# A change to a kernel

A Trainium2 kernel in raw Bass. Each change is traced through the code before it is run; then its result is given, and at the end why.

## The inputs

From the reference program:

~~~python
kernel_name = 'mk_seq_postln_d1_jaxref_r8_310f0e'
~~~

The reference program's inputs, by name, type and shape:

~~~text
L0_attn_x: float32 [16, 512, 128]
L0_attn_Wq: float32 [128, 128]
L0_attn_Wk: float32 [128, 128]
L0_attn_Wv: float32 [128, 128]
L0_attn_Wo: float32 [128, 128]
L0_attn_G1: float32 [128, 8]
L0_attn_G2: float32 [8, 128]
L0_attn_gamma: float32 [128]
L0_attn_beta: float32 [128]
L0_attn_theta: float32 [16, 1, 8]
L0_ffn_router_w: float32 [8, 128]
L0_ffn_rg: float32 [8, 128, 512]
L0_ffn_ru: float32 [8, 128, 512]
L0_ffn_rd: float32 [8, 512, 128]
L0_ffn_sg: float32 [128, 1024]
L0_ffn_su: float32 [128, 1024]
L0_ffn_sd: float32 [1024, 128]
~~~

## The kernel

This version passes the check below. Parts that the changes do not touch are left out, as marked.

~~~python
import concourse.bass as bass
from concourse import mybir
from contextlib import ExitStack
f32 = mybir.dt.float32
f32r = mybir.dt.float32r
bf16 = mybir.dt.bfloat16
i32 = mybir.dt.int32
u32 = mybir.dt.uint32
ALU = mybir.AluOpType
ACT = mybir.ActivationFunctionType
AX = mybir.AxisListType
P = 128
D = 128
B, S = 16, 512
NC = S // P
T = 64
# ... lines 17 to 29 left out
GROUPS = [(0, 4), (4, 4), (8, 2)]
# ... lines 31 to 36 left out
def build(nc, x, wqk, wvg, g1t, g2, wo, gamma, beta, theta, rwt, rg, ru, rd, sg, su, sd, out):
# ... lines 38 to 40 left out
    with ctx:
        def sb(name, shape, dt=f32):
            return ctx.enter_context(nc.sbuf_tensor(name, shape, dt))
        def sem(name):
            return ctx.enter_context(nc.semaphore(name))
# ... lines 46 to 50 left out
        causal = sb("causal", [P, T])
        before = sb("before", [P, P], bf16)
# ... lines 53 to 65 left out
        COARSE, FINE = S // 32, 32
        PARTS = 2 * (COARSE + FINE)
        table = sb("table", [P, 2, S])
# ... lines 69 to 75 left out
        wvg_hi, wvg_lo = we_hi[:, 1, 1, 0:2 * D], we_lo[:, 1, 1, 0:2 * D]
# ... lines 77 to 79 left out
        xhi = xgT_hi[:, 1, 0:2 * S].rearrange("p (i n) -> p i n", i=2)
        xlo = xgT_lo[:, 1, 0:2 * S].rearrange("p (i n) -> p i n", i=2)
        sq = sb("sq", [P, 2, S])
        QT = sb("QT", [P, 2, 2, 2, 2 * P])
        KT = sb("KT", [P, 2, 2, S])
# ... lines 85 to 91 stand in the diff
        shift_by, turns, sines = (steps[:, 2 * PARTS * i:2 * PARTS * (i + 1)].rearrange("p (i a) -> p i a", i=2) for i in range(3))
        angle = steps[:, 6 * PARTS:7 * PARTS]
        oT = sb("oT", [P, 2, S])
        th = sb("th", [P, 2, S])
        wvg_s = th[:, 1, 0:2 * D]
# ... lines 97 to 102 left out
        x1T = sb("x1T", [P, S])
# ... lines 104 to 118 left out
        seen = sb("seen", [P, 8], bf16)
# ... lines 120 to 140 left out
        ye = flat(VP)[:, 0:2 * CT * D].rearrange("p (e j d) -> p e j d", e=2, j=CT)
        wraw = flat(QT).rearrange("p (e g n) -> p e g n", e=2, g=2)
        wd = flat(KT)[:, 0:2 * FR].rearrange("p (e f d) -> p e f d", e=2, f=FR // P)
        with nc.sbuf_tensor("hidden_rounded", [P, FS // P, S], f32r) as place:
            hs_hi = place[:]
        he = sb("he", [P, 2, FR // P, S])
        sraw = [flat(he)[:, FS * i:FS * (i + 1)] for i in range(3)]
        hs = flat(he).rearrange("p (f n) -> p f n", n=S)
        hs_lo = [part[:, S * k:S * (k + 1)] for part in (flat(we_hi[:, 0]), flat(we_lo[:, 0]), xgT_hi[:, 0], xgT_lo[:, 0]) for k in (0, 1)]
        ac = q_space[:, 0:NB * NC * P].rearrange("p (i c d) -> p i c d", i=NB, c=NC)
# ... lines 151 to 159 left out
        EB2 = ctx.enter_context(nc.psum_tensor("energy_banks", [P, 2, 512], f32))
        EG2 = ctx.enter_context(nc.psum_tensor("energy_and_gate_banks", [P, 2, 512], f32))
        banks = [ctx.enter_context(nc.psum_tensor(f"bank{i}", [P, 512], f32)) for i in range(4)]
        PB, OB, SBK, GB, UB = banks[0:2], EG2[:, 0], banks[2], EG2[:, 1], banks[3]
        AV2 = EB2[:, :, 4 * T:8 * T]
        EB = [EB2[:, 0], EB2[:, 1], GB, UB]
        ld_w = sem("weights_loaded"); ld_q = sem("wqk_loaded"); ld_g = sem("wv_g1_g2_loaded"); ld_t = sem("theta_loaded"); z_vp = sem("values_cleared"); z_qm = sem("q_by_head_cleared"); ld_x = sem("x_loaded"); c_pool = sem("pool_constants"); c_id = sem("identity")
        c_dve = sem("dve_constants"); c_sin = sem("table_ready"); c_g = sem("g1g2_product"); a_wq = sem("wqk_hi_ready"); v_wq = sem("wqk_lo_ready"); v_ang = sem("angles_ready"); a_g = sem("g1g2_copied"); a_wvg = sem("wvg_hi_ready"); v_wvg = sem("wvg_lo_ready"); a_bf = sem("before_ready"); c_warm = sem("act_table_warm")
# ... lines 168 to 174 left out
        pe_av = sem("attention_out")
# ... lines 176 to 181 left out
        pe_dn = sem("shared_down")
        a_hh = sem("hidden_hi"); v_hl = sem("hidden_lo"); a_dT = sem("down_copied"); pe_dT = sem("down_turned_back")
# ... lines 184 to 189 stand in the diff
        v_x1 = sem("x1_ready"); v_lg = sem("logits_copied"); v_rt = sem("route_steps"); v_M = sem("choices_ready")
        v_gap = sem("gap_ready"); v_slot = sem("slots_ready"); v_pos = sem("positions_read")
# ... lines 192 to 207 left out
        def need(eng, s, value):
            if value > 0:
                eng.wait_ge(s, value)
# ... lines 211 to 227 left out
        def q_by_head(eng, par, g2, h, loaded):
            rows = slice(16 * h, 16 * h + 16)
            eng.dma_start(QM[rows, g2, h % 2].rearrange("p t c n -> p (t c n)"),
                          QT[rows, par, g2].rearrange("p t n -> p (t n)")).then_inc(loaded, 16)
# ... lines 232 to 248 left out
            return 8 * b + ((-1, 1) if b == B - 1 else (-1, 3))[k]
        def normed_by_act(b):
# ... lines 251 to 256 stand in the diff
            return within(f, 3, DIRECT + 2)
        def no_ffn(b):
            return DIRECT + 2 <= b < B
        def input_bank(n):
            return (UB if n == 1 else PB[0])[:]
        def position_bank(b):
            if no_ffn(b):
                return (UB[:] if b < B - 1 else PB[1])[:, 0:8 * NC]
# ... lines 265 to 285 left out
        def _(sp):
# ... lines 287 to 290 left out
            for dst, src in [(g1t_s, g1t), (g2_s, g2), (wvg_s[:, 0:D], wvg)]:
                sp.dma_start(dst, src).then_inc(ld_g, 16)
            for dst, src in [(bet[:], beta.rearrange("(o d) -> o d", o=1).broadcast_to([P, D])), (wo_s[:], wo), (rwt_s[:], rwt),
                             (gam[:], gamma.rearrange("(o d) -> o d", o=1).broadcast_to([P, D]))]:
                sp.dma_start(dst, src).then_inc(ld_w, 16)
# ... lines 296 to 304 left out
                sp.dma_start(wraw[:, par, 1], ru[e]).then_inc(e_ld, 16)
                sp.dma_start(wd[:, par], rd[e].rearrange("(f p) d -> p f d", p=P)).then_inc(e_ld, 16)
# ... lines 307 to 313 stand in the diff
                    need(sp, g_xb, b + 1)
                    sp.dma_start(xin[:, par], x_v[b + 2]).then_inc(ld_x, 16)
# ... lines 316 to 325 left out
                def double(f, fp, i):
                    need(sp, a_silu, 4 * f + 2 * i + 2)
                    need(sp, pe_av, 4 * (f - 1))
# ... lines 329 to 332 left out
                    for g2 in (0, 1):
                        rows = sq[P // 2 * g2:P // 2 * (g2 + 1), i]
                        for t2 in (0, 1):
                            if i == 0:
                                sp.dma_start(QT[t2::2, fp, :, g2], rows.rearrange("p (t n) -> p t n", t=2)).then_inc(once_ld[0], 16)
                            else:
                                sp.dma_start(KT[t2::2, fp, g2], rows).then_inc(once_ld[1], 16)
# ... lines 340 to 350 left out
                if within(b, -1, 14):
                    if b == -1:
                        sp.wait_ge(z_qm, 1)
                    need(sp, v_qk, 4 * b + 6)
                    for g2 in (0, 1):
# ... lines 356 to 361 stand in the diff
                    load_weights(0, 0)
                    keep_sum(SPARE, DIRECT)
# ... lines 364 to 413 left out
        def _(gp):
# ... lines 415 to 437 left out
            for n, rows in ((13, slice(0, T)), (14, slice(T, P))):
                gp.wait_ge(c_pool, n)
                g.affine_select(out=causal[rows], in_=causal[rows], compare_op=ALU.is_ge, fill=0.0, base=0,
                                pattern=[[1, T]], channel_multiplier=-1).then_inc(c_pool, 1)
# ... lines 442 to 444 left out
            for n, rows in ((16, slice(0, T)), (17, slice(T, P))):
                hm = headmask[rows].rearrange("p t (h j) -> p t h j", h=4)
# ... lines 447 to 449 left out
            for n, rows in ((18, slice(0, T)), (19, slice(T, P))):
                hm = headmask[rows].rearrange("p t (h j) -> p t h j", h=4)
# ... lines 452 to 455 left out
            g.iota(x1[:, 0, :, D], [[1, NC]], base=-2 * S, channel_multiplier=NC,
                   allow_small_or_imprecise_dtypes=True).then_inc(c_pool, 1)
            g.iota(x1[:, 1, :, D], [[1, NC]], base=-S, channel_multiplier=NC,
# ... lines 459 to 463 left out
            g.tensor_tensor(by_copy(wqk_lo), raw_by_copy, by_copy(wqk_hi.bitcast(f32)), ALU.subtract).then_inc(v_wq, 1)
# ... lines 465 to 472 stand in the diff
                for h in range(4, 8):
# ... lines 474 to 479 stand in the diff
                    need(gp, v_ve, 2 * n - 1)
# ... lines 481 to 484 left out
                def split_shared(i):
# ... lines 486 to 488 left out
                    g.tensor_tensor(lo, sraw[i], hi.bitcast(f32), ALU.subtract).then_inc(s_w, 1)
# ... lines 490 to 494 left out
                def dispatch(n, js):
# ... lines 496 to 500 left out
                    for j in js:
                        if n == B - 1 and j == 4:
                            first_rstd(B)
                        g.indirect_dma_start(out=xg_d, out_offset=bass.IndirectOffsetOnAxis(ap=slot[:, n % 2, j:j + 1], axis=0),
                                             in_=x1[:, n % 2, j % NC, :], in_offset=None, bounds_check=SLOTS - 1,
# ... lines 506 to 511 stand in the diff
                    need(gp, pe_E, 8 * b + 2)
# ... lines 513 to 515 left out
                    need(gp, pe_av, 4 * b + 1)
                    fill(4 * b - 3)
                    first_rstd(b)
                    need(gp, pe_av, 4 * b + 2)
                    fill(4 * b - 2)
                    need(gp, pe_av, 4 * b + 3)
                    fill(4 * b - 1)
                if 3 <= b < DIRECT + 2:
                    q = shared_turn(b)
                    need(gp, pe_av, 4 * b + 1)
# ... lines 526 to 528 left out
                    need(gp, pe_av, 4 * b + 2)
# ... lines 530 to 535 left out
                    need(gp, pe_av, 4 * b + 3)
# ... lines 537 to 541 left out
                elif b == DIRECT + 2:
                    need(gp, pe_av, 4 * b + 1)
# ... lines 544 to 547 left out
                    need(gp, pe_av, 4 * b + 2)
# ... lines 549 to 551 left out
                    need(gp, pe_av, 4 * b + 3)
# ... lines 553 to 608 left out
            def split(k, kp):
                for i in (0, 1):
# ... lines 611 to 613 left out
                    g.tensor_tensor(we_lo[:, kp, i], wraw[:, kp, i], we_hi[:, kp, i].bitcast(f32),
                                    ALU.subtract).then_inc(e_w, 1)
# ... lines 616 to 618 left out
            def step(e, par):
# ... lines 620 to 623 left out
                for n, (t0, cnt) in enumerate(GROUPS):
                    need(gp, e_y, 3 * e + n + 1)
                    for t in range(t0, t0 + cnt):
                        g.indirect_dma_start(out=sum_d, out_offset=bass.IndirectOffsetOnAxis(ap=goal_i[:, par, t:t + 1], axis=0),
# ... lines 628 to 640 left out
        def _(act):
            a = nc.scalar
            act.dma_start(theta_s[1::2], theta.rearrange("(h t d) i -> t h d i", t=2, d=HD)[1]).then_inc(ld_t, 16)
            act.wait_ge(c_pool, 1)
# ... lines 645 to 651 stand in the diff
            def silu(f, par, i):
                if projected_once(f):
# ... lines 654 to 656 left out
                    a.activation(sq[:, i], PB[i][:], ACT.Silu).then_inc(a_silu, 2)
# ... lines 658 to 664 left out
                a.activation(sq[:, i % 2], PB[i % 2][:], ACT.Silu).then_inc(a_silu, 1)
            def copy_out(b, c, par):
                need(act, pe_av, 4 * b + c + 1)
                need(act, pe_wo, b - 1)
                a.activation(oT[:, par, P * c:P * (c + 1)].rearrange("p (s n) -> p s n", s=2), AV2[:, :, T * c:T * (c + 1)],
                             ACT.Copy).then_inc(a_out, 1)
# ... lines 671 to 679 stand in the diff
                a.activation(dst, src, ACT.Tanh, scale=0.5).then_inc(a_th, 1)
            def shared_silu(b, f, q=None):
# ... lines 682 to 687 left out
            def hidden_hi(b, f, q=None):
                q = shared_turn(b) if q is None else q
                if q is not None:
# ... lines 691 to 694 left out
                    a.activation(hs_hi[:, f], sf[:, n % SF], ACT.Copy).then_inc(a_hh, 1)
            def copy_down(q):
                need(act, pe_dn, q + 1)
                need(act, pe_dT, q)
                a.activation(down_T(q), UB[:], ACT.Copy).then_inc(a_dT, 1)
# ... lines 700 to 711 left out
            def step(b, par):
                f, fp = b + 1, 1 - par
                front, core = within(b, -1, 14), within(b, 0, B - 1)
                def input_hi(n=f):
                    need(act, pe_xT, n + 1)
                    need(act, pe_vg, 2 * n)
                    a.activation(xhi[:, 0], input_bank(n), ACT.Copy).then_inc(a_xhi, 1)
                def rows_turned():
                    need(act, pe_x1T, b - 1)
                    a.activation(x1T[:], PB[1][:], ACT.Copy).then_inc(a_x1T, 1)
                def rows_hi():
                    need(act, a_x1T, b - 1)
                    a.activation(xhi[:, 1], x1T[:], ACT.Copy).then_inc(a_x1h, 1)
                def keys_by_token():
                    for i in (0, 1):
                        need(act, pe_kt, 2 * f + i + 1)
                        need(act, pe_S, NS * (f - 1))
                        a.activation(Kt[:, fp, 2 * i:2 * i + 2], PB[i][:].rearrange("p (c n) -> p c n", c=2),
                                     ACT.Copy).then_inc(a_kt, 1)
                def opening():
                    input_hi()
                    clear(q_space[:, 0:16 * P], 16 * P).then_inc(z_qm, 1)
                    act.wait_ge(v_ang, 1)
                    a.activation(sines[:], sines[:], ACT.Sin).then_inc(c_sin, 1)
                    act.wait_ge(ld_g, 3 * 16)
# ... lines 737 to 757 stand in the diff
                    copy_out(b, 0, par)
                    if b > 0:
                        silu(f, fp, 1)
                    silu(f, fp, 2)
                    copy_out(b, 1, par)
                    silu(f, fp, 3)
# ... lines 764 to 770 stand in the diff
                    keys_by_token()
                def with_feed_forward():
                    if b == 2:
                        input_hi()
# ... lines 775 to 780 stand in the diff
                        if shared_turn(b - 1) is not None:
# ... lines 782 to 787 stand in the diff
                    copy_out(b, 0, par)
                    shared_silu(b, 0)
# ... lines 790 to 812 left out
                def with_spare_pairs():
                    s0, s1 = spare_turn(b, 0), spare_turn(b, 1)
# ... lines 815 to 823 stand in the diff
                    silu(f, fp, 0)
                    if b == DIRECT + 2:
# ... lines 826 to 853 left out
                    second_choice(b, par)
                    if b == DIRECT + 2:
# ... lines 856 to 861 stand in the diff
                    copy_out(b, 0, par)
                    shared_silu(b, s1, SPARE)
# ... lines 864 to 870 left out
                elif b < 2:
                    first_blocks()
                elif b < DIRECT + 2:
                    with_feed_forward()
                elif b < B - 1:
                    with_spare_pairs()
                else:
                    last_block()
# ... lines 879 to 887 stand in the diff
                need(act, pe_gt, n + 1)
                need(act, v_h, n - 1)
                if r == RELOADED and f == 0:
                    need(act, v_hl, 8 * RELOADED)
                a.activation(sf[:, f % 2], (GB[:], EB2[:, 0])[f % 2], ACT.Silu).then_inc(a_sf, 1)
# ... lines 893 to 896 left out
            a.activation(xhi[:, 1], OB[:], ACT.Copy).then_inc(a_x1h, 1)
# ... lines 898 to 900 left out
            a.activation(x1T[:], PB[1][:], ACT.Copy).then_inc(a_x1T, 1)
# ... lines 902 to 907 left out
            a.activation(x1T[:], PB[1][:], ACT.Copy).then_inc(a_x1T, 1)
            act.wait_ge(pe_again, 2)
            act.wait_ge(pe_up, 8 * AGAIN)
            a.activation(xhi[:, 1], OB[:], ACT.Copy).then_inc(a_x1h, 1)
# ... lines 912 to 914 left out
            def split_late(r, n):
                need(act, m_x1T, n)
                a.activation(x1T[:], PB[1][:], ACT.Copy).then_inc(m_a, 1)
                need(act, m_a, n)
                need(act, pe_up, 8 * r)
                a.activation(xhi[:, 1], x1T[:], ACT.Copy).then_inc(a_x1h, 1)
            def step(e, par):
                def split(k, kp, groups):
                    for i in groups:
# ... lines 924 to 927 left out
                        a.activation(xgT_hi[:, kp, P * t0:P * (t0 + n)], PB[(3 * kp + i) % 2][:, 0:P * n],
                                     ACT.Copy).then_inc(e_hi, 1)
# ... lines 930 to 950 left out
            def group(g):
# ... lines 952 to 958 left out
                def shared_silu(f):
                    need(act, pe_gt, 8 * r + f + 1)
                    need(act, v_h, 8 * r + f - 1)
                    a.activation(sf[:, f % 2], (GB[:], EB2[:, 0])[f % 2], ACT.Silu).then_inc(a_sf, 1)
# ... lines 963 to 982 left out
        def _(dve):
# ... lines 984 to 986 left out
            def link(ins):
                n_c[0] += 1
                ins.then_inc(c_dve, 1)
# ... lines 990 to 1010 left out
            v.tensor_tensor(xlo[:, 0], PB[0][:], xhi[:, 0].bitcast(f32), ALU.subtract).then_inc(v_xlo, 1)
# ... lines 1012 to 1035 left out
            def mask(b, par, c):
                if within(b, 0, B - 1):
                    need(dve, pe_av, 4 * b + c - 1)
                    for i in (0, 1):
                        need(dve, pe_E, 8 * b + 2 * c + i + 1)
                        v.tensor_tensor(EM[:, c % 2, i].rearrange("p (r h) n -> p r h n", r=2),
                                        (EG2, EB2)[i][:, :, 0:4 * T].rearrange("p r (h n) -> p r h n", h=4),
                                        causal[:].unsqueeze(1).unsqueeze(1).broadcast_to([P, 2, 4, T]), ALU.mult).then_inc(v_mask, 1)
# ... lines 1044 to 1049 left out
            def shared_add(q, rows, bank=UB):
# ... lines 1051 to 1057 left out
                v.tensor_tensor(xs[:, q % 2], rows, bank[:].rearrange("p (c d) -> p c d", c=NC), ALU.add).then_inc(v_xs, 1)
# ... lines 1059 to 1065 left out
            def hidden_lo(b, f, q=None):
                q = shared_turn(b) if q is None else q
                if q is not None:
                    n = 8 * q + f
                    need(dve, a_hh, n + 1)
                    v.tensor_tensor(hs_lo[f], sf[:, n % SF], hs_hi[:, f].bitcast(f32), ALU.subtract).then_inc(v_hl, 1)
            def moments(src, dst, n, s_bn, s_ag):
                for c in range(NC):
                    v.bn_stats(st[:, c], src[:, c]).then_inc(s_bn, 1)
# ... lines 1075 to 1078 left out
            def scale_x1(b, buf):
# ... lines 1080 to 1082 left out
                for c in range(0 if normed_by_act(b) else NC):
                    v.tensor_scalar(x1[:, buf, c, 0:D], s1[:, c], mv2[:, c, 0:1], rr[:, buf, 0, c:c + 1],
                                    ALU.subtract, ALU.mult).then_inc(v_x1, 1)
                v.tensor_scalar(x1[:, buf, :, D], x1[:, buf, :, D], 2.0 * S, None, ALU.add).then_inc(v_tok, 1)
# ... lines 1087 to 1130 left out
            def copy_logits(b):
                need(dve, pe_lg, b - 1)
                v.tensor_copy(lg[:].rearrange("p c e -> p (c e)"), PB[1][:, 0:8 * NC]).then_inc(v_lg, 1)
# ... lines 1134 to 1141 left out
            def choices(b, par):
                R = 9 * (b - 2)
                v.tensor_tensor(gap[:], m8[:, :, 0], m8[:, :, 1], ALU.subtract).then_inc(v_rt, 1)
# ... lines 1145 to 1172 left out
            def step(b, par):
# ... lines 1174 to 1176 left out
                def input_lo(n=f):
                    need(dve, a_xhi, n + 1)
                    need(dve, pe_vg, 2 * n)
                    v.tensor_tensor(xlo[:, 0], input_bank(n), xhi[:, 0].bitcast(f32), ALU.subtract).then_inc(v_xlo, 1)
                def rows_of_block_lo():
                    need(dve, a_x1h, b - 1)
                    v.tensor_tensor(xlo[:, 1], x1T[:], xhi[:, 1].bitcast(f32), ALU.subtract).then_inc(v_x1l, 1)
# ... lines 1184 to 1385 left out
            def spread_hidden(r, f):
# ... lines 1387 to 1391 left out
                v.tensor_tensor(hs[:, f], sf[:, f % 2], (UB[:], EB2[:, 1])[f % 2], ALU.mult).then_inc(v_h, 1)
            def rows_lo(r):
                need(dve, a_x1h, r + 1)
                v.tensor_tensor(xlo[:, 1], OB[:], xhi[:, 1].bitcast(f32), ALU.subtract).then_inc(v_x1l, 1)
# ... lines 1396 to 1429 left out
            def split_late(n, r):
                need(dve, a_x1h, r + 1)
                v.tensor_tensor(xlo[:, 1], x1T[:], xhi[:, 1].bitcast(f32), ALU.subtract).then_inc(v_x1l, 1)
            def step(e, par):
# ... lines 1434 to 1446 left out
                def split(k, kp, groups):
                    for i in groups:
# ... lines 1449 to 1452 left out
                        cols = slice(P * t0, P * (t0 + n))
                        v.tensor_tensor(xgT_lo[:, kp, cols], PB[(3 * kp + i) % 2][:, 0:P * n],
                                        xgT_hi[:, kp, cols].bitcast(f32), ALU.subtract).then_inc(e_lo, 1)
# ... lines 1456 to 1466 left out
                def rows(n):
# ... lines 1468 to 1490 left out
            def group(g):
# ... lines 1492 to 1510 left out
                def hidden(f):
# ... lines 1512 to 1516 left out
                    v.tensor_tensor(hs[:, f], sf[:, f % 2], (UB[:], EB2[:, 1])[f % 2], ALU.mult).then_inc(v_h, 1)
# ... lines 1518 to 1574 left out
        def _(pe):
# ... lines 1576 to 1581 left out
            def project(f, i):
# ... lines 1583 to 1598 left out
                elif i == 2:
# ... lines 1600 to 1604 left out
                cols = slice(P * i, P * (i + 1))
                if once:
                    cols = slice(2 * P * i, 2 * P * (i + 1), 2)
                    three(PB[bank][:], wqk_hi[:, cols], wqk_lo[:, cols], xhi[:, 0], xlo[:, 0]).then_inc(pe_qk, 2)
                    return
                three(PB[bank][:], wqk_hi[:, cols], wqk_lo[:, cols], xhi[:, 0], xlo[:, 0]).then_inc(pe_qk, 1)
            def down_by_column(q, parts):
                for f in parts:
# ... lines 1613 to 1617 left out
                    ins = t.matmul(UB[:], sd_lo[:, f], hs_hi[:, f], start=False, stop=(f == 7))
                    if f == 7:
                        ins.then_inc(pe_dn, 1)
            def down_back(q, bank):
                need(pe, a_dT, q + 1)
                for c in range(NC):
                    ins = t.transpose(bank[:, P * c:P * (c + 1)], down_T(q)[:, P * c:P * (c + 1)], ident[:])
                ins.then_inc(pe_dT, 1)
            def from_states(b, par, c):
# ... lines 1627 to 1629 left out
                cols = slice(T * c, T * (c + 1))
                for crossed in (1, 0):
                    for s in (0, 1):
                        k, j = 2 * c + s, (s + crossed) % 2
                        rows = slice(T * j, T * j + T)
                        for half in (0, 1):
                            if k > 0:
                                o = T * half + 32 * j
                                ins = t.matmul(AV2[o:o + 32, s, cols], SM[rows, k - 1, 32 * half:32 * half + 32],
                                               QT[rows, par, c // 2, half, P * (c % 2) + T * s:P * (c % 2) + T * (s + 1)],
                                               start=True, stop=False)
                    if crossed:
# ... lines 1642 to 1656 stand in the diff
                front, core = within(b, -1, 14), within(b, 0, B - 1)
                back, route = within(b, 1, B), within(b, 2, B + 1)
                def energies(c):
# ... lines 1660 to 1663 left out
                        if b == 0:
                            need(pe, g_q0[c // 2], P // 2)
# ... lines 1666 to 1677 stand in the diff
                                    ins.then_inc(pe_E, 1)
                def state(c, i):
# ... lines 1680 to 1682 left out
                    if k == 0:
                        need(pe, a_kt, 2 * b + 2)
                        need(pe, a_v, 4 * b + 4)
# ... lines 1686 to 1688 left out
                    tok = slice(T * i, T * (i + 1))
                    for half in (0, 1):
                        for j in range(4):
                            ins = t.matmul(SBK[32 * j:32 * j + 32, 32 * half:32 * half + 32],
                                           Kt[tok, par, c, P * half + 32 * j:P * half + 32 * j + 32],
                                           v_rows(par, c, half, j // 2, tok), start=(k == 0 and half == 0), stop=True,
                                           skip_group_check=True)
                    ins.then_inc(pe_S, 1)
                def shared_gate(f, q=None):
                    q = shared_turn(b) if q is None else q
                    n = 8 * q + f
                    ff = slice(P * f, P * (f + 1))
# ... lines 1701 to 1706 left out
                    elif f in (0, 1, 3, 6):
# ... lines 1708 to 1710 left out
                def shared_up(f, q=None):
                    q = shared_turn(b) if q is None else q
                    n = 8 * q + f
                    ff = slice(P * f, P * (f + 1))
# ... lines 1715 to 1723 left out
                def states_and_out(c):
                    if c > 0 and core:
                        from_states(b, par, c - 1)
                    elif c == 0 and back:
# ... lines 1728 to 1734 left out
                    elif c == 0 and back:
# ... lines 1736 to 1740 left out
                def input_turned(n=f):
# ... lines 1742 to 1744 left out
                    for c in range(NC):
                        ins = t.transpose(input_bank(n)[:, P * c:P * (c + 1)], xin[:, n % 2, c], ident[:])
                    ins.then_inc(pe_xT, 1)
                def values_projected(i):
                    need(pe, a_silu, 4 * f + 4 if projected_once(f) else 4 * f + 3 + i)
# ... lines 1750 to 1756 stand in the diff
                    ins.then_inc(pe_vg, 1)
                def keys_turned():
                    need(pe, v_qk, 4 * f + 4)
                    for i in (0, 1):
                        need(pe, a_v, 4 * f + 2 * i + 2)
                        need(pe, a_th, 2 * f + i + 1)
                        for c in (0, 1):
                            for half in (0, 1):
                                ins = t.transpose(PB[i][:, 256 * c + P * half:256 * c + P * half + P],
                                                  KT[:, fp, half, P * (2 * i + c):P * (2 * i + c + 1)], ident[:])
                        ins.then_inc(pe_kt, 1)
                def opening():
                    input_turned()
                    pe.wait_ge(ld_g, 3 * 16)
                    t.matmul(PB[1][:, 0:D], g1t_s, g2_s, start=True, stop=True).then_inc(c_g, 1)
# ... lines 1772 to 1923 left out
            def turn_x1(b, par):
# ... lines 1925 to 1931 left out
                for c in range(NC):
                    ins = t.transpose(PB[1][:, P * c:P * (c + 1)], x1[:, par, c, 0:D], ident[:])
                ins.then_inc(pe_x1T, 1)
            def project_out(b):
# ... lines 1936 to 1940 left out
                for c in range(NC):
                    ins = t.matmul(PB[0][:, P * c:P * (c + 1)], oT[:, (b - 1) % 2, P * c:P * (c + 1)], wo_s[:],
                                   start=True, stop=True)
                ins.then_inc(pe_wo, 1)
            def logits(b):
                need(pe, a_x1T, b - 1)
                need(pe, a_silu, 4 * last(b + 1) + (0 if shared_turn(b) is not None else 2))
                for c in range(NC):
                    ins = t.matmul(PB[1][:, 8 * c:8 * c + 8], x1T[:, P * c:P * (c + 1)], rwt_s[:], start=True, stop=True)
                ins.then_inc(pe_lg, 1)
# ... lines 1951 to 1965 left out
            def three_r(dst, tok):
                t.matmul(dst, xhi[:, 0, tok], wvg_hi, start=True, stop=False)
# ... lines 1968 to 1975 stand in the diff
                ff = slice(P * f, P * (f + 1))
# ... lines 1977 to 1982 left out
                three((GB[:], EB2[:, 0])[f % 2], ws_hi[:, 0, ff], ws_lo[:, 0, ff], xhi[:, 1], xlo[:, 1]).then_inc(pe_gt, 1)
# ... lines 1984 to 1989 left out
                three((UB[:], EB2[:, 1])[f % 2], ws_hi[:, 1, ff], ws_lo[:, 1, ff], xhi[:, 1], xlo[:, 1]).then_inc(pe_up, 1)
            def spread_down(r, cs):
                need(pe, v_h, 8 * r + 7)
                need(pe, sd_ld, 16)
                for c in cs:
                    for f in range(8):
                        if c == 0 and f == 7:
                            need(pe, v_h, 8 * (r + 1))
                        ins = t.matmul(UB[:, P * c:P * (c + 1)], hs[:, f, P * c:P * (c + 1)], sd_s[:, f],
                                       start=(f == 0), stop=(f == 7))
                if NC - 1 in cs:
                    ins.then_inc(pe_dn, 1)
            def turn_again(k, rows):
                need(pe, a_x1h, RELOADED + k)
                need(pe, v_x1l, RELOADED + k)
                for c in range(NC):
                    ins = t.transpose(OB[:, P * c:P * (c + 1)], rows[:, c, 0:D], ident[:])
                ins.then_inc(pe_again, 1)
# ... lines 2008 to 2034 left out
            def turn_late(n):
                need(pe, m_x1[1 - n % 2], 16 * ((n + 1) // 2 + 1))
                for c in range(NC):
                    ins = t.transpose(PB[1][:, P * c:P * (c + 1)], x1t[:, 1 - n % 2, c], ident[:])
                ins.then_inc(m_x1T, 1)
            def step(e, par):
                def turn_rows(k, kp, groups):
                    need(pe, e_ldx, 16 * (k + 1))
                    for i in groups:
# ... lines 2044 to 2046 left out
                        for c in range(n):
                            ins = t.transpose(PB[bank][:, P * c:P * (c + 1)], xg[:, kp, t0 + c, 0:D], ident[:])
                        ins.then_inc(e_xT, 1)
                def gate_up(n):
                    cols = slice(P * GROUPS[n][0], P * (GROUPS[n][0] + GROUPS[n][1]))
# ... lines 2052 to 2055 left out
                    for f in range(4):
                        need(pe, e_h, 12 * e + 4 * n + f - 1)
                        ff = slice(P * f, P * (f + 1))
                        for gu in (0, 1):
                            if e == 0 and n == 0 and f == 1 and gu == 1:
                                pe.wait_ge(v_xs, EARLY)
                            three(EB[2 * gu + f % 2][:, 0:w], we_hi[:, par, gu, ff], we_lo[:, par, gu, ff],
                                  xgT_hi[:, par, cols], xgT_lo[:, par, cols]).then_inc((e_gt, e_gu)[gu], 1)
                def down(n):
# ... lines 2065 to 2067 left out
                    for c in range(GROUPS[n][1]):
                        for f in range(4):
                            ins = t.matmul((OB, SBK)[hp][:, P * c:P * (c + 1)], he[:, hp, f, P * c:P * (c + 1)],
                                           wd[:, par, f], start=(f == 0), stop=(f == 3))
                    ins.then_inc(e_dn, 1)
# ... lines 2073 to 2091 left out
            def group(g):
# ... lines 2093 to 2097 left out
                for f in range(8):
# ... lines 2099 to 2101 left out
                    three((GB[:], EB2[:, 0])[f % 2], ws_hi[:, 0, ff], ws_lo[:, 0, ff], xhi[:, 1], xlo[:, 1]).then_inc(pe_gt, 1)
# ... lines 2103 to 2105 left out
                    three((UB[:], EB2[:, 1])[f % 2], ws_hi[:, 1, ff], ws_lo[:, 1, ff], xhi[:, 1], xlo[:, 1]).then_inc(pe_up, 1)
# ... lines 2107 to 2109 left out
                for c in range(NC):
                    bank = GB if g == LATE - 1 and c > 1 else UB
                    for f in range(8):
                        if c == 0 and f == 7:
                            need(pe, v_h, 8 * (r + 1))
                        ins = t.matmul(bank[:, P * c:P * (c + 1)], hs[:, f, P * c:P * (c + 1)], sd_s[:, f],
                                       start=(f == 0), stop=(f == 7))
                    if g == LATE - 1 and c == 1:
                        ins.then_inc(m_half, 1)
                ins.then_inc(pe_dn, 1)
# ... lines 2120 to 2143 left out
~~~

## The check

Each version is built for the chip and then run in the instruction-level simulator with its race detector on. The run must end, and the outputs must be finite and agree with the reference within bounds. A version can fail by a data race, a semaphore race, a deadlock, NaN or inf, wrong values, a read of memory that it has not written, or a refusal by the build. The simulator fills memory that was never written with NaN and refuses most reads of bytes that still belong to an earlier tile. The race detector takes semaphore waits and drains, with what follows from them, as order. Queue order serves between TensorE's matmuls and transposes, except in the row-tile case below; on another engine it does not order a compute instruction's write after an earlier compute instruction's read, whatever the distance. It also counts as data races, when nothing orders them, two engines on one PSUM bank and 32-partition quadrant, reads included; two matmuls from different row tiles of one tiling mode into one bank and quadrant; and two Pool instructions in which different Q7 cores both read or both write the same 16 partitions, the cores being counted from each operand's start partition. A wait on an engine's compute instruction covers its earlier compute instructions. Most reads of SBUF or PSUM bytes last written under another tensor's name are refused, padding included.

## Change 1, to the kernel above

~~~diff
--- before.py
+++ after.py
@@ -85,7 +85,9 @@
         q_space = sb("QM", [P, 8 * S])
         QM = q_space[:, 0:4 * S].rearrange("p (g h t c n) -> p g h t c n", g=2, t=2, c=2, h=2)
         Kt = sb("Kt", [P, 2, NC, 256])
-        VP = sb("VP", [P, 2, NC, 512])
+        VP = sb("VP", [P, 2, 2, NC, 256])
+        VN = q_space[:, 4 * S:6 * S].rearrange("p (b c n) -> p b c n", b=2, c=NC)
+        VS = q_space[:, 6 * S:8 * S].rearrange("p (c n) -> p c n", c=NC)
         EM = sb("EM", [P, 2, 2, 8, T])
         SM = sb("SM", [P, NS, 128])
         steps = SM[:].rearrange("p k n -> p (k n)")
@@ -184,6 +186,7 @@
         a_x1h = sem("x1hi_ready"); v_x1l = sem("x1lo_ready"); a_sf = sem("shared_silu"); v_h = sem("shared_hidden"); v_xs = sem("shared_added")
         pe_pos = sem("positions")
         a_xhi = sem("xhi_ready"); a_silu = sem("silu_ready"); a_v = sem("v_ready"); a_th = sem("gate_ready")
+        a_vs = sem("values_staged"); g_vp = sem("values_by_pair"); vp_in = sem("values_moved"); z_vs = sem("staging_cleared")
         a_kt = sem("kt_ready"); a_out = sem("out_copied"); a_x1T = sem("x1T_ready"); a_tw = sem("route_tanh")
         v_xlo = sem("xlo_ready"); v_qk = sem("qk_turned"); v_mask = sem("energies_masked"); v_S = sem("state_masked")
         v_y = sem("gated"); v_bn = sem("stats"); v_ag = sem("moments"); v_lm = sem("means_negated"); v_ve = sem("variance_eps"); v_ln = sem("ln_steps")
@@ -251,6 +254,16 @@
             return shared_turn(b) is not None
         def normed_before(b):
             return min(max(b - 2, 0), DIRECT)
+        def by_pair(v, rows, upper, t2=None):
+            w = v[rows]
+            steps = [[40, 4]] if not upper else [[40, 2]]
+            return bass.AP(tensor=w.tensor, offset=w.offset + (16 + 48 * t2 if upper else 0), ap=[list(w.ap[0]), [128, 2 * NC], *steps, [1, 8]])
+        def heads(par, rows, upper, t2=None):
+            w = VN[rows, par]
+            steps = [[48, 2]] if not upper else []
+            return bass.AP(tensor=w.tensor, offset=w.offset + (16 + 16 * t2 if upper else 0), ap=[list(w.ap[0]), [64, 2 * NC], *steps, [1, 16]])
+        def groups_swapped(w):
+            return w[:, 0:D].rearrange("p (t j n) -> p j t n", t=2, j=2)
         def by_copy(w):
             return w.rearrange("p (h d t) -> p h t d", t=2, d=HD)
         def projected_once(f):
@@ -307,7 +320,15 @@
             def load_rows(e, par):
                 sp.dma_start(xg[:, par], xg_r[e]).then_inc(e_ldx, 16)
             xg_r = xg_d.rearrange("(e p j) d -> e p j d", e=E, p=P)
+            def move_values(b, par):
+                need(sp, a_vs, 3 * (b + 1))
+                need(sp, pe_av, 4 * (b - 1))
+                need(sp, z_vp, min(b, 1) + 1)
+                sp.dma_start(VP[T:P, par, 0], VS[0:T]).then_inc(vp_in, 16)
+                sp.dma_start(VP[0:T, par, 1], VS[T:P]).then_inc(vp_in, 16)
             def step(b, par):
+                if 0 < b < B:
+                    move_values(b, par)
                 if within(b, 0, 13):
                     need(sp, ld_x, 16 * (b + 2))
                     need(sp, pe_xT, b + 1)
@@ -356,6 +377,8 @@
                         need(sp, pe_E, 8 * b + 4 * g2 + 4)
                         for h in range(4 if b == -1 else 8):
                             q_by_head(sp, 1 - par, g2, h, g_qm[g2])
+                        if b == -1 and g2 == 0:
+                            move_values(0, 0)
                 if b == B:
                     sp.wait_ge(pe_av, 4 * B)
                     sp.dma_start(sd_s, sd.rearrange("(f p) d -> p f d", p=P)).then_inc(sd_ld, 16)
@@ -465,8 +488,10 @@
             g.memset(empty[:], 0.0).then_inc(c_pool, 1)
             gp.wait_ge(c_pool, 24)
             g.memset(empty[:].rearrange("p (j w) -> p j w", w=RW)[:, :, D:D + 1], NOWHERE).then_inc(c_pool, 1)
-            gp.wait_ge(a_wvg, 1)
-            g.tensor_tensor(wvg_lo, wvg_s, wvg_hi.bitcast(f32), ALU.subtract).then_inc(v_wvg, 1)
+            gp.wait_ge(a_wvg, 2)
+            g.tensor_tensor(wvg_lo[:, 0:D].rearrange("p (j t n) -> p j t n", j=2, t=2), groups_swapped(wvg_s),
+                            wvg_hi[:, 0:D].bitcast(f32).rearrange("p (j t n) -> p j t n", j=2, t=2), ALU.subtract).then_inc(v_wvg, 1)
+            g.tensor_tensor(wvg_lo[:, D:2 * D], wvg_s[:, D:2 * D], wvg_hi[:, D:2 * D].bitcast(f32), ALU.subtract).then_inc(v_wvg, 1)
             gp.wait_ge(z_qm, 1)
             gp.wait_ge(v_qk, 2)
             for g2 in (0, 1):
@@ -474,6 +499,14 @@
                     q_by_head(gp, 0, g2, h, g_q0[g2])
             xg_r = xg_d.rearrange("(e p j) d -> e p (j d)", e=E, p=P)
             gp.wait_ge(ld_w, 4 * 16)
+            def pair_values(b, par):
+                need(gp, a_v, 4 * b + 4)
+                need(gp, pe_av, 4 * (b - 1))
+                need(gp, z_vp, min(b, 1) + 1)
+                g.tensor_copy(by_pair(VP[:, par, 0], slice(0, T), 0), heads(par, slice(0, T), 0)).then_inc(g_vp, 1)
+                for t2 in (0, 1):
+                    g.tensor_copy(by_pair(VP[:, par, 1], slice(T, P), 1, t2), heads(par, slice(T, P), 1, t2)).then_inc(g_vp, 1)
+                gp.wait_ge(g_vp, 3 * (b + 1))
             def step(b, par):
                 f = b + 1
                 def first_rstd(n):
@@ -506,6 +539,10 @@
                                              oob_is_err=False).then_inc(g_sc[n % 2], 16)
                 def fill(e):
                     gp.dma_start(xg_r[e], empty[:]).then_inc(g_fill, 16)
+                if b == -1:
+                    pair_values(0, 0)
+                elif 0 < b < B:
+                    pair_values(b, par)
                 if b in (1, 2):
                     gp.wait_ge(c_pool, 25)
                     gp.wait_ge(g_qm[1], loads_of_q(b))
@@ -645,7 +682,7 @@
             a.activation(warm[:], zeros[:, 0:1], ACT.Silu).then_inc(c_warm, 1)
             def clear(t, count):
                 return a.activation(t.rearrange("p (a n) -> p a n", n=P), zeros[:].unsqueeze(1).broadcast_to([P, count // P, P]), ACT.Copy)
-            clear(VP[:, 0].rearrange("p c n -> p (c n)"), 4 * 512).then_inc(z_vp, 1)
+            clear(VP[:, 0].rearrange("p s c n -> p (s c n)"), 4 * 512).then_inc(z_vp, 1)
             act.wait_ge(ld_q, 16)
             hi_by_copy, raw_by_copy = by_copy(wqk_hi), sq[:, 0].rearrange("p (h t d) -> p h t d", t=2, d=HD)
             a.activation(hi_by_copy, raw_by_copy, ACT.Copy).then_inc(a_wq, 1)
@@ -671,9 +708,7 @@
             def values(f, par, i):
                 need(act, pe_vg, 2 * f + i + 1)
                 need(act, pe_av, 4 * (f - 1))
-                for c in (0, 1):
-                    src = PB[i][:, 256 * c:256 * c + D].rearrange("p (j i d) -> p j i d", j=4, i=4)
-                    a.activation(vp_view(par, 2 * i + c), src, ACT.Copy).then_inc(a_v, 1)
+                a.activation(VN[:, par, 2 * i:2 * i + 2], PB[i][:].rearrange("p (c n) -> p c n", c=2)[:, :, 0:D], ACT.Copy).then_inc(a_v, 2)
                 need(act, v_y, f - 1)
                 src = PB[i][:].rearrange("p (c n) -> p c n", c=2)[:, :, D:2 * D]
                 dst = th[:, par].rearrange("p (c n) -> p c n", c=NC)[:, 2 * i:2 * i + 2]
@@ -737,21 +772,24 @@
                     act.wait_ge(c_g, 1)
                     a.activation(wvg_s[:, D:2 * D], PB[1][:, 0:D], ACT.Copy).then_inc(a_g, 1)
                     act.wait_ge(a_g, 1)
-                    a.activation(wvg_hi, wvg_s, ACT.Copy).then_inc(a_wvg, 1)
+                    a.activation(wvg_hi[:, 0:D].rearrange("p (j t n) -> p j t n", j=2, t=2), groups_swapped(wvg_s), ACT.Copy).then_inc(a_wvg, 1)
+                    a.activation(wvg_hi[:, D:2 * D], wvg_s[:, D:2 * D], ACT.Copy).then_inc(a_wvg, 1)
+                    clear(q_space[:, 6 * S:8 * S], 2 * S).then_inc(z_vs, 1)
                     for i in range(4):
                         silu(f, fp, i)
-                    act.wait_ge(z_vp, 1)
                     values(f, fp, 0)
                     values(f, fp, 1)
+                    stage_values(f, fp)
                     input_hi(1)
                     keys_by_token()
                 def first_blocks():
                     if b > 0:
                         input_hi()
                     else:
-                        clear(VP[:, 1].rearrange("p c n -> p (c n)"), 4 * 512).then_inc(z_vp, 1)
+                        clear(VP[:, 1].rearrange("p s c n -> p (s c n)"), 4 * 512).then_inc(z_vp, 1)
                     if b > 0:
                         copy_out(b - 1, 3, 1 - par)
+                        stage_values(b, par)
                     silu(f, fp, 0)
                     if b == 0:
                         silu(f, fp, 1)
@@ -764,7 +802,6 @@
                     if b == 0:
                         act.wait_ge(c_pool, 25)
                         a.activation(before[:], before_f, ACT.Copy).then_inc(a_bf, 1)
-                        act.wait_ge(z_vp, 2)
                     values(f, fp, 0)
                     values(f, fp, 1)
                     copy_out(b, 2, par)
@@ -775,6 +812,7 @@
                     copy_out(b - 1, 3, 1 - par)
                     if b > 2:
                         scaled(b - 1, par)
+                        stage_values(b, par)
                         input_hi()
                         rows_turned()
                         rows_hi()
@@ -782,6 +820,7 @@
                             copy_down(shared_turn(b - 1))
                         silu(f, fp, 0)
                     else:
+                        stage_values(b, par)
                         silu(f, fp, 0)
                         rows_turned()
                         rows_hi()
@@ -815,9 +854,11 @@
                     if b == DIRECT + 2:
                         copy_out(b - 1, 3, 1 - par)
                         scaled(b - 1, par)
+                        stage_values(b, par)
                         input_hi()
                         copy_down(shared_turn(b - 1))
                     else:
+                        stage_values(b, par)
                         input_hi()
                         copy_out(b - 1, 3, 1 - par)
                         shared_silu(b, s0, SPARE)
@@ -856,6 +897,7 @@
                         hidden_hi(b, s1, SPARE)
                 def last_block():
                     s0, s1 = spare_turn(b, 0), spare_turn(b, 1)
+                    stage_values(b, par)
                     shared_silu(b, s0, SPARE)
                     copy_out(b - 1, 3, 1 - par)
                     hidden_hi(b, s0, SPARE)
@@ -879,9 +921,14 @@
             def second_choice(b, par):
                 need(act, v_gap, b - 1)
                 a.activation(x1[:, par, :, D + 2], gapr[:], ACT.Tanh, scale=0.5).then_inc(a_tw, 1)
-            def vp_view(par, c):
-                v = VP[:, par, c]
-                return bass.AP(tensor=v.tensor, offset=v.offset, ap=[list(v.ap[0]), [128, 4], [40, 4], [1, 8]])
+            def stage_values(b, par):
+                need(act, a_v, 4 * b + 4)
+                need(act, vp_in, 32 * b)
+                if b == 0:
+                    act.wait_ge(z_vs, 1)
+                a.activation(by_pair(VS, slice(T, P), 0), heads(par, slice(T, P), 0), ACT.Copy).then_inc(a_vs, 1)
+                for t2 in (0, 1):
+                    a.activation(by_pair(VS, slice(0, T), 1, t2), heads(par, slice(0, T), 1, t2), ACT.Copy).then_inc(a_vs, 1)
             stage1(act, step)
             def spread_silu(r, f):
                 n = 8 * r + f
@@ -1642,15 +1689,16 @@
                         ins.then_inc(pe_sm, 1)
             def attend(b, par, c):
                 need(pe, pe_sm, 4 * b + c + 1)
+                need(pe, g_vp, 3 * (b + 1))
+                need(pe, vp_in, 32 * (b + 1))
                 cols = slice(T * c, T * (c + 1))
-                for i in range(4):
+                for g in (0, 1):
                     for s in (0, 1):
-                        keys = slice(T * s, T * (s + 1))
-                        for j in range(4):
-                            h = 4 * j + i
-                            ins = t.matmul(AV2[32 * j:32 * j + 32, s, cols], VP[keys, par, c, 32 * h:32 * h + 32],
-                                           EM[keys, c % 2, h % 8 // 4, h % 4 // 2 * 4 + h // 8 * 2 + h % 2],
-                                           start=(2 * c + s == 0 and i == 0), stop=(i == 3))
+                        for j in (0, 1):
+                            for t2 in (0, 1):
+                                o, pair = T * t2 + 32 * j, 32 * (4 * j + 2 * t2 + g)
+                                ins = t.matmul(AV2[o:o + 32, s, cols], VP[:, par, s, c, pair:pair + 32], EM[:, c % 2, j, 4 * t2 + 2 * s + g],
+                                               start=(2 * c + s == 0 and g == 0), stop=(g == 1))
                 ins.then_inc(pe_av, 1)
             def step(b, par):
                 f, fp = b + 1, 1 - par
@@ -1666,12 +1714,12 @@
                     need(pe, v_mask, 8 * b + 2 * c)
                     need(pe, a_out, 4 * b + c)
                     need(pe, a_sf, gates_before(b, c))
-                    for t2 in (0, 1):
-                        for s in (0, 1):
-                            tok = slice(T * s, T * (s + 1))
+                    for s in (0, 1):
+                        tok = slice(T * s, T * (s + 1))
+                        for t2 in (0, 1):
                             for r in range(4):
-                                rows = slice(32 * r, 32 * r + 32)
-                                ins = t.matmul((EG2, EB2)[r // 2][T * s:T * (s + 1), r % 2, 2 * T * t2:2 * T * (t2 + 1)],
+                                rows, o = slice(32 * r, 32 * r + 32), T * ((r + t2) % 2)
+                                ins = t.matmul((EG2, EB2)[r // 2][o:o + T, t2, 2 * T * s:2 * T * (s + 1)],
                                                KT[rows, par, t2, P * c + T * s:P * c + T * (s + 1)],
                                                QM[rows, c // 2, :, t2, c % 2, tok], start=True, stop=True)
                                 if t2 == 1 and s == 1 and r % 2 == 1:
@@ -1750,7 +1798,7 @@
                     if projected_once(f):
                         need(pe, v_y, f - 1)
                     if f == 0:
-                        pe.wait_ge(v_wvg, 1)
+                        pe.wait_ge(v_wvg, 2)
                     for c in (0, 1):
                         tok = slice(P * (2 * i + c), P * (2 * i + c + 1))
                         ins = three_r(PB[i][:, 256 * c:256 * c + 256], tok)
@@ -1968,8 +2016,7 @@
                 t.matmul(dst, xhi[:, 0, tok], wvg_lo, start=False, stop=False)
                 return t.matmul(dst, xlo[:, 0, tok], wvg_hi, start=False, stop=True)
             def v_rows(par, c, half, j, tok):
-                v = VP[tok, par, c]
-                return bass.AP(tensor=v.tensor, offset=v.offset + 256 * half + 128 * j, ap=[list(v.ap[0]), [40, 4], [1, 8]])
+                return VN[tok, par, c, T * j + 32 * half:T * j + 32 * half + 32]
             stage1(pe, step)
             def spread_pair(r, f):
                 n = 8 * r + f
~~~

### Trace

1. Hunks in order.
- VP becomes [P,2,2,NC,256], the same 4096 floats. VN is q_space[2048:3072], VS is q_space[3072:4096].
- New semaphores a_vs, g_vp, vp_in, z_vs.
- New access patterns by_pair, heads, groups_swapped.
- SP: move_values, two DMAs VS to VP, for b=0 inside the QM load and at the top of steps 1..15.
- Pool: wvg_lo written in two instructions; pair_values, three copies VN to VP.
- ACT: VP clears re-viewed; values writes VN in one instruction (a_v += 2); wvg_hi in two instructions; VS cleared; both z_vp waits removed; stage_values copies VN to VS; vp_view removed.
- PE: attend contracts over 128 rows; energies changes its output place and loop order; v_wvg wait 2; v_rows reads VN.

2. Patterns and bounds. q_space has 4096 floats a row. `by_pair` lower: [128,8],[40,4],[1,8], last element 7·128+120+7 = 1023, inside 1024. Upper, t2=1: 64+896+40+7 = 1007. `heads` lower: [64,8],[48,2],[1,16], last 448+48+15 = 511, inside VN's 512 per parity; upper t2=1: 32+448+15 = 495. Counts match: 256 to 256 lower, 128 to 128 upper. All operands are fp32 SBUF, so Pool may take them. VP does not grow, so space is unchanged.

3. First writes. `clear(q_space[:, 0:16 * P], ...)` covers [0:2048], QM only. VN[par] is fully written by `values` i=0,1 (2 × 256 floats on 128 partitions) before `need(act, a_v, 4 * b + 4)`. VS is cleared whole, and `act.wait_ge(z_vs, 1)` orders the first staging after it. VP[:,0] and VP[:,1] are cleared; Pool and SP now hold `need(.., z_vp, min(b, 1) + 1)`: 1 for b=0, 2 for b=1. The removed ACT waits guarded ACT's writes into VP, which are gone. No unwritten byte is read here.

4. Counts. a_v: 2 per call, 4 per block, as before; `keys_turned` needs 4f+2i+2, still even. a_wvg reaches 2, v_wvg reaches 2, and both waits were raised. a_vs and g_vp gain 3 per block; waits are 3(b+1): 3, 6, ..., 48. vp_in gains 32 per block. Can two blocks' DMAs be in flight on vp_in together? move_values(b) needs a_vs 3(b+1), and stage_values(b) first needs `vp_in, 32 * b`, the full total of earlier moves. Waits fall only on multiples of 32, so no later DMA can fill an earlier count. This closes.

5. VS and VP reuse. Staging b overwrites VS after vp_in 32b, when DMA b-1 has finished reading. VP[par] for block b is overwritten after `pe_av, 4 * (b - 1)`: for b=2 this is 4, the last attend of block 0. Pool writes VP[0:T,par,0] and VP[T:P,par,1]; the DMAs write VP[T:P,par,0] and VP[0:T,par,1]. These are disjoint. attend waits on both g_vp and vp_in.

6. VN reuse. values(f) overwrites VN[f%2] after pe_av 4(f-1), the end of attend(f-2). That attend waited g_vp 3(f-1) and vp_in 32(f-1), which follow Pool's and ACT's reads of VN for block f-2. PE's `state` reads of VN for f-2 precede `pe_vg` of block f in PE queue order, and values waits `pe_vg, 2 * f + i + 1`. All three readers are covered.

7. Pool cores. Lower copy: source and destination both rows 0..63. Upper copies: both rows 64..127, start partition 64, so counted cores 0..3 serve 64..127 in each. The lower and upper copies touch different partitions, and `gp.wait_ge(g_vp, 3 * (b + 1))` closes the group. The wvg_lo pair start at partition 0 with the same mapping. No core conflict.

8. Deadlock? At b=-1 SP runs move_values(0,0) between g2=0 and g2=1 of the QM load. It needs a_vs 3, from ACT's opening, which needs pe_vg and PB-only work of PE's opening. Energies of block 0 come later, so the delay of g_qm[1] forms no cycle. For b≥1 staging needs vp_in 32b from SP's `move_values` of block b-1, and SP needs pe_av 4(b-1), a block behind. The rest of the SP and Pool steps is left out; the printed waits all point backward.

9. Energies: which banks? `rows = slice(32 * r, 32 * r + 32)` makes r the row tile of a 32-row tiling mode (K=32, M=64).
Before: output `(EG2, EB2)[r // 2][T*s.., r % 2, ..]`. r=0 EG2 bank 0, r=1 EG2 bank 1, r=2 EB2 bank 0, r=3 EB2 bank 1. Each row tile owned one bank.
After: output `[o:o + T, t2, 2*T*s:..]`, `o = T * ((r + t2) % 2)`. For s=0:
- t2=0: r0 EG2 bank 0, partitions 0–63; r1 EG2 bank 0, 64–127; r2 EB2 bank 0, 0–63; r3 EB2 bank 0, 64–127.
- t2=1: r0 EG2 bank 1, 64–127; r1 EG2 bank 1, 0–63; r2 EB2 bank 1, 64–127; r3 EB2 bank 1, 0–63.
s=1 repeats the same map at columns 128..255. Two row tiles now share a bank. Do they share a quadrant? r0 and r1 take opposite halves of each bank in every trip, likewise r2 and r3. The rule of the check is bank and quadrant, so each bank × quadrant still has one row tile. The Trainium skill, PSUM — Partial Sum Buffer, quotes a vendor rule per bank, but measures the collision per bank × quadrant. Within one energies call there is no conflict.

10. Against neighbours on PE. attend now uses K=128, M=32 and writes AV2 = EB2 columns 256..511, bank s, quadrant o/32; no row tiles among them. Energies after it are of another tiling mode, so queue order holds. `from_states` (K=64) writes AV2 and `crossed` signals pe_sm, which attend still waits on. EG2 is also OB and GB, written by K=128 matmuls. `start=True` of energies clears bits in EB2, over the same four quadrants of both banks per call as before.

11. Written-bits in attend. `start=(2 * c + s == 0 and g == 0)`: for c=0, s=0 each of four quadrants (o = 0, 64, 32, 96) gets one start at g=0 and one add at g=1. For k>0, from_states started that quadrant: o = T·half+32j covers all four in bank s. Correct accumulation.

12. pe_E and mask. Increments fall at s=1, t2=1, r=1 and r=3: two per chunk. r=1 is the last write to EG2; later matmuls write EB2 only while DVE reads EG2. r=3 is the last of all. `mask` needs 8b+2c+i+1 and reads columns 0:256 of both banks on 128 partitions, all written. `causal` is built alike on both halves.

13. Index meaning. EM[:, c%2, j, 4·t2+2s+g] is bank pair j, bank t2, sub-chunk s, head-in-pair g. Partition half (r+t2)%2 holds row group r=2j+r%2. VP slot s holds that sub-chunk's 64 keys on both halves: s=0 native on 0..63, moved to 64..127; s=1 the reverse. After groups_swapped, column = 64j+32·t2+16·(r%2)+8g+d. Lower pattern: per (c,j) block of 128, sources 0,8,48,56 go to 0,40,80,120: pairs 0,1 (t2=0) take r%2=0 at lanes 0,8; pairs 2,3 (t2=1) take r%2=1 at lanes 16,24. Lower partitions hold r%2=t2, which agrees. Upper: t2=0 sources 16,24 go to 16,56 (lanes 16,24); t2=1 sources 32,40 go to 64,104 (lanes 0,8). Upper holds r%2=1-t2, agreeing. Lanes 16·(r%2)+8g are distinct; output at 64·t2+32j restores wvg's column order, and v_rows `T * j + 32 * half` matches. The remaining lanes stay zero, since each half keeps one pattern and VS is zero elsewhere.

14. Later aliases. `ac` lies in q_space and `ye` in VP; their first uses are left out.

15. Weighing. No fault follows from the printed lines. The riskiest new access is two row tiles writing one bank in energies; `o = T * ((r + t2) % 2)` keeps them in separate quadrants. The next is the VN overwrite, closed through pe_av and attend's new waits. A race in left-out lines remains the main possibility. The version should pass.

Verdict before the run: it passes the check (chance of passing: 69 in 100).

### Result

The version failed with a data race.

~~~text
RaceCondition: Serialization hazard (Pool instruction with Q7 core 4 reading SBUF partitions 64-79 then Pool instruction with Q7 core 0 reading SBUF partitions 64-79): the earlier instruction is Pool instruction #52 and engine Pool is only synchronized with Pool instructions through #51 when the current instruction issues; two Q7 cores both reading, or both writing, the same 16 SBUF partitions at the same time can corrupt data and hang the Pool engine (seen on trn2 hardware). Make the Pool engine wait for the earlier instruction's completion before it issues the current one.
Earlier instruction:
I-997 :  PL TensorTensor wait:S[shared_split]>=3 out=[dt.float32r@ws_lo_set+1024:[[2048, 128], [1, 1024]]] in=[dt.float32@he_set+1024:[[4096, 128], [1, 1024]], dt.float32@ws_hi_set+1024:[[2048, 128], [1, 1024]]] op=AluOpType.subtract  update:S[shared_split]++1
Current instruction:
I-1001 :  PL TensorCopy out=[dt.float32@VP_set+265232:[[4096, 64], [128, 8], [40, 2], [1, 8]]] in=[dt.float32@QM_set+264720:[[4096, 64], [64, 8], [1, 16]]]  update:S[values_by_pair]++1
~~~

## Trying a fix

The message names two Pool reads of partitions 64-79. The earlier is the `split_shared` subtraction: 128 partitions from 0, hence core 4. The current is the first upper copy in `pair_values`: 265232 is 64·4096 + 3088, so partition 64, `VP[:, 1, 1]` plus 16, hence core 0. The lower copy between them starts at 0, so its cores agree with the subtraction's, and nothing waits for either: Pool is synchronized through #51, the subtraction is #52. The change's `slice(T, P)` copies set this off; the closing `g_vp` wait guards only what follows them. A repair must complete every earlier full-width Pool instruction before the upper copies. Waiting for the lower copy's own increment, `3 * b + 1`, covers them all, whichever piece of work preceded. The closing wait stays.

~~~diff
--- before.py
+++ after.py
@@ -505,4 +505,5 @@
                 need(gp, z_vp, min(b, 1) + 1)
                 g.tensor_copy(by_pair(VP[:, par, 0], slice(0, T), 0), heads(par, slice(0, T), 0)).then_inc(g_vp, 1)
+                gp.wait_ge(g_vp, 3 * b + 1)
                 for t2 in (0, 1):
                     g.tensor_copy(by_pair(VP[:, par, 1], slice(T, P), 1, t2), heads(par, slice(T, P), 1, t2)).then_inc(g_vp, 1)
~~~

Block b starts with `g_vp` at 3b, and the lower copy alone makes it 3b+1, so the wait is exact and needs no other engine. It orders both upper copies after the subtraction and all older Pool work, in every block. The two upper copies share one core mapping, and the closing wait protects the next full-width instruction. No count or space changes. What remains is a second fault behind this one, most likely around `ac` in `q_space`, whose first writes are left out. Chance of passing: 80 in 100.

The patched version failed with a data race.

~~~text
RaceCondition: Serialization hazard (Pool instruction with Q7 core 4 reading SBUF partitions 64-79 then Pool instruction with Q7 core 0 reading SBUF partitions 64-79): the earlier instruction completes at semaphore $186 >= 128 and engine Pool has only waited for $186 >= 0 when the current instruction issues; two Q7 cores both reading, or both writing, the same 16 SBUF partitions at the same time can corrupt data and hang the Pool engine (seen on trn2 hardware). Make the Pool engine wait for the earlier instruction's completion before it issues the current one.
Earlier instruction:
[cut]
~~~

### A second try, on top of the first

The first cause was right and the first patch fell short. The wait at `3 * b + 1` completed the compute instruction, but the same clash remains with an instruction that completes through another semaphore, $186 at 128, of which Pool has waited for nothing. Both instructions are cut from the message. The earlier is likely the indirect DMA in `dispatch`: it reads 128 rows of `slot` from partition 0, so core 4 reads 64-79, and eight of them at 16 on one `g_sc` make 128. The current one is likely again an upper copy in `pair_values`, core 0 from `slice(T, P)`. Waiting for each DMA would depend on counts left out. The repair removes the odd mapping: ACT makes both upper copies in `stage_values`, Pool keeps the copy that starts at 0, and `a_vs` and `g_vp` are recounted.

~~~diff
--- before.py
+++ after.py
@@ -322,5 +322,5 @@
             xg_r = xg_d.rearrange("(e p j) d -> e p j d", e=E, p=P)
             def move_values(b, par):
-                need(sp, a_vs, 3 * (b + 1))
+                need(sp, a_vs, 5 * (b + 1))
                 need(sp, pe_av, 4 * (b - 1))
                 need(sp, z_vp, min(b, 1) + 1)
@@ -505,8 +505,5 @@
                 need(gp, z_vp, min(b, 1) + 1)
                 g.tensor_copy(by_pair(VP[:, par, 0], slice(0, T), 0), heads(par, slice(0, T), 0)).then_inc(g_vp, 1)
-                gp.wait_ge(g_vp, 3 * b + 1)
-                for t2 in (0, 1):
-                    g.tensor_copy(by_pair(VP[:, par, 1], slice(T, P), 1, t2), heads(par, slice(T, P), 1, t2)).then_inc(g_vp, 1)
-                gp.wait_ge(g_vp, 3 * (b + 1))
+                gp.wait_ge(g_vp, b + 1)
             def step(b, par):
                 f = b + 1
@@ -931,4 +928,7 @@
                 for t2 in (0, 1):
                     a.activation(by_pair(VS, slice(0, T), 1, t2), heads(par, slice(0, T), 1, t2), ACT.Copy).then_inc(a_vs, 1)
+                need(act, z_vp, min(b, 1) + 1)
+                for t2 in (0, 1):
+                    a.activation(by_pair(VP[:, par, 1], slice(T, P), 1, t2), heads(par, slice(T, P), 1, t2), ACT.Copy).then_inc(a_vs, 1)
             stage1(act, step)
             def spread_silu(r, f):
@@ -1691,5 +1691,5 @@
             def attend(b, par, c):
                 need(pe, pe_sm, 4 * b + c + 1)
-                need(pe, g_vp, 3 * (b + 1))
+                need(pe, g_vp, b + 1)
                 need(pe, vp_in, 32 * (b + 1))
                 cols = slice(T * c, T * (c + 1))
~~~

No Pool copy of the change now starts at partition 64, so dispatches and full-width work meet one core mapping. `values` has already waited for `pe_av` at 4(b-1), which frees `VP` for ACT, and `z_vp` covers the clears. `a_vs` gains five per block; SP waits for all five, so `vp_in` carries ACT's writes to PE. `g_vp` gains one. No wait points forward. The risk is a later fault hidden so far, such as an alias in left-out lines. Chance of passing: 79 in 100.

The patched version passed the check.

The run confirms that with the upper copies on ACT no clash is left in the simulator; the patched version was not run on a chip. This cures the fault. It gives up pairing the upper values on Pool. The first try's "covers them all, whichever piece of work preceded" is false, and so is its claim to order the upper copies after "all older Pool work": the second run shows an earlier instruction whose completion Pool had to await on $186. Its "A repair must complete every earlier full-width Pool instruction before the upper copies" is false too, since the patch that passed adds no such wait and moves the copies instead. Naming `dispatch` and its eight DMAs was a guess at left-out lines. Both instructions are cut from the second message, so neither run shows which ones clashed there.

## Why change 1 failed

The deciding rule is the check's, repeated by both messages: two unordered Pool instructions must not both read, or both write, the same 16 partitions through different Q7 cores, counted from each operand's start partition. Before the change no such copy started at partition 64 there, so the mappings did not meet.

The second run adds a limit. A wait on a Pool compute instruction's increment covers Pool's earlier compute work, whichever semaphore that work counts on: the wait on `g_vp` covered the subtraction, which counts on `s_w`. It did not cover the instruction that the second message gives only by its count, $186 at 128. A DMA that Pool issues is such a case, since it is complete only when its own semaphore has the full count.

Removing the odd start removes the need for either wait.

This kernel was not run on a chip. The messages report corruption and hangs on trn2.

The trace in hindsight. Step 7 went wrong. It noted "start partition 64, so counted cores 0..3 serve 64..127", then compared the three copies with each other, said of the `wvg_lo` pair only that they have "the same mapping", though a start at partition 0 gives 64–79 to core 4, and ended "No core conflict."

It took `gp.wait_ge(g_vp, 3 * (b + 1))` to close the group. That wait orders only what follows the copies, not what precedes them. The step assumed, without checking, that earlier Pool work had finished.

The printed code showed `pair_values(b, par)` ahead of the step's other printed Pool work, with no wait on a Pool semaphore before its copies, while `split_shared` runs a Pool `tensor_tensor` and `dispatch` issues `g.indirect_dma_start`. The loop over `causal[rows]` puts `gp.wait_ge(c_pool, n)` before its `slice(T, P)` instruction, a guard the upper copies lacked. For b=0 the chain `a_v`, `pe_vg`, `v_wvg, 2` covered the `wvg_lo` pair; for later blocks no printed chain covers all the Pool work issued since the closing wait of the block before.

Step 15's "No fault follows from the printed lines" rested on step 7 and fell with it. It then ranked the energies banks as riskiest, yet the patched version keeps those lines. The bounds of step 2 recount correctly.

To carry over. When a change adds or moves a Pool instruction, count its cores from each operand's start partition and compare them with those of the Pool instructions before it as well as after it, across the loop trip. Where different cores both read or both write the same 16 partitions, even in different tensors, look for a wait that orders the two. Check separately the DMAs that Pool issues, since a wait on a compute instruction does not cover their completion.
